# A change to a kernel

A Trainium2 kernel in raw Bass. Each change is traced through the code before it is run; then its result is given, and at the end why.

## The inputs

From the reference program:

~~~python
kernel_name = 'mk_lm_tower_d1_tok_ids256_r4_ca94a4'
~~~

The reference program's inputs, by name, type and shape:

~~~text
x: int32 [2, 1024]
L0_tok_embedding: float32 [32000, 64]
L0_tok_gates: float32 [32000]
L0_attn_ln_g: float32 [64]
L0_attn_ln_b: float32 [64]
L0_attn_w1: float32 [64, 64]
L0_attn_b1: float32 [64]
L0_attn_w2: float32 [64, 64]
L0_attn_b2: float32 [64]
L0_attn_w3: float32 [64, 64]
L0_attn_b3: float32 [64]
L0_attn_down_w: float32 [64, 128]
L0_attn_down_b: float32 [64]
L0_attn_hconv_w: float32 [64, 64, 3]
L0_attn_hconv_b: float32 [64]
L0_attn_f_inproj: float32 [2, 256, 64]
L0_attn_f_convw: float32 [2, 128, 4]
L0_attn_f_convb: float32 [2, 128]
L0_attn_f_xproj: float32 [2, 36, 128]
L0_attn_f_dtw: float32 [2, 128, 4]
L0_attn_f_dtb: float32 [2, 128]
L0_attn_f_Alog: float32 [2, 128, 16]
L0_attn_f_D: float32 [2, 128]
L0_attn_f_outw: float32 [2, 64, 128]
L0_attn_f_rms: float32 [2, 64]
L0_attn_b_inproj: float32 [2, 256, 64]
L0_attn_b_convw: float32 [2, 128, 4]
L0_attn_b_convb: float32 [2, 128]
L0_attn_b_xproj: float32 [2, 36, 128]
L0_attn_b_dtw: float32 [2, 128, 4]
L0_attn_b_dtb: float32 [2, 128]
L0_attn_b_Alog: float32 [2, 128, 16]
L0_attn_b_D: float32 [2, 128]
L0_attn_b_outw: float32 [2, 64, 128]
L0_attn_b_rms: float32 [2, 64]
L0_ffn_gate_w: float32 [64, 64]
L0_ffn_lattice_weights: float32 [64, 64, 64]
L0_ffn_out_w: float32 [64, 64]
L0_ffn_out_b: float32 [64]
L0_ffn_ln_g: float32 [64]
L0_ffn_ln_b: float32 [64]
~~~

## The kernel

This version passes the check below. Parts that the changes do not touch are left out, as marked.

~~~python
from contextlib import ExitStack
import concourse.bass as bass
from concourse import mybir
F32 = mybir.dt.float32
F32R = mybir.dt.float32r
I32 = mybir.dt.int32
U32 = mybir.dt.uint32
ALU = mybir.AluOpType
ACT = mybir.ActivationFunctionType
AX_X = mybir.AxisListType.X
P = 128
V, D = 32000, 64
NB, T = 2, 1024
J = T // P
NC = NB * J
HALF = NC // 2 * D
DI, NS, TAPS, RANK = 128, 16, 4, 4
GR = P // NS
NG = DI // GR
H = 512
BLOCKS = 4
STEPS = 2 * NG
E, TOPK = 64, 6
ES, DS = 16, 8
NE, ND = E // ES, D // DS
# ... lines 26 to 30 left out
WX, WZ, CW, XB, XC, X4, DTW = 0, 128, 256, 512, 640, 768, 896
RMS, CONVB, DTB, WPACK = 1024, 1025, 1026, 1027
RES = NG + 1
IDN, SUM, ONE, IOTA, CEPS, C1, CPACK = 0, 128, 256, 384, 448, 449, 450
SEL, SELE, SPACK = 0, 1024, 1536
# ... lines 36 to 52 stand in the diff
def step_no(unit, s):
    return 2 * STEPS * unit[0] + STEPS * unit[1] + s
def unit_no(unit):
    return 2 * unit[0] + unit[1]
def prep_no(unit, kind, k=0):
    i, b = unit
    if kind == K_MS:
        if isinstance(i, int) and unit == (0, 0):
            return k + 1
        i, b = (i, 0) if b else (i - 1, 1)
    first = 0 if b else 1
    at = {K_XI: 2 * k, K_Z: 2 * k + 1, K_DT: 4, K_DP: 4 + first + k, K_MS: 6 + first + k,
          K_BC: 8 + first + k}[kind]
    if isinstance(i, int) and (i, b) == (BLOCKS - 1, 1) and kind == K_BC:
        at -= 2
    return 2 + PER_BLOCK * i + 13 * b + at + 1
def x_at(i, b):
    return (NB * (i % 2) + b) * T
def x_no(slot, b, half):
    return 4 * slot + 2 * b + half + 1
# ... lines 73 to 75 left out
    first = until(s - 1) + 1 if s > -AHEAD else 0
    return [(u, t % STEPS) for t in range(first, until(s) + 1) for u in ((cur if t < STEPS else nxt),) if u is not None]
def run_slots(loop, slot, prepare, normalise, opening, close):
# ... lines 79 to 118 left out
    rest_of_block(BLOCKS - 1, True)
def tower_kernel(nc, ids, table, wpack, outw, res, consts, spack, mpack, rows, lattice, out):
    with ExitStack() as ctx:
        def sb(name, shape, dt=F32):
            return ctx.enter_context(nc.sbuf_tensor(name, shape, dt))
        def sem(name):
            return ctx.enter_context(nc.semaphore(name))
        stack = [sb(f"stack{b}", [P, 4 * T], F32R) for b in range(NB)]
# ... lines 127 to 133 stand in the diff
        reside = sb("reside", [P, BLOCKS * RES])
        alog = sb("alog", [P, BLOCKS * NG])
        neg_a = sb("neg_a", [P, BLOCKS * NG])
        last_h = sb("last_h", [P, NG])
        a_cur, a_next = sb("a_cur", [P, NG]), sb("a_next", [P, NG])
        wraw = sb("wraw", [P, WPACK])
        out_w = sb("out_w", [P, P])
        w_xi = sb("w_xi", [P, 2 * DI])
        w_z = sb("w_z", [D, DI])
        w_dt = sb("w_dt", [P, DI])
        skip = sb("skip", [P, DI])
# ... lines 145 to 160 left out
        xs = cut(2 * NB * T)
        after_xs = place[0]
        xn2 = cut(T + 4)
        scr_a, scr_b, scr_c, scr_r = cut(T), cut(T), cut(T), cut(T)
        dl, uu = cut(T), cut(T)
        xi, sz, brep, crep = [cut(T)], [cut(T)], [cut(T)], [cut(T)]
# ... lines 167 to 171 left out
        yz = [cut(H) for _ in range(2)]
# ... lines 173 to 176 left out
        o_a, o_b = ([cut(J * D) for _ in range(NB)] for _ in range(2))
# ... lines 178 to 182 left out
        c_cat, c_feat = [cut(T) for _ in range(NB)], [cut(T) for _ in range(NB)]
        c_a, c_b, c_rest, c_weighed, c_x = ([cut(J * D) for _ in range(NB)] for _ in range(5))
        assert place[0] <= after_spare
        c_mean = [hn[:, b * J * D:(b + 1) * J * D] for b in range(NB)]
        c_gate = [x2[:, b * J * D:(b + 1) * J * D] for b in range(NB)]
# ... lines 188 to 191 left out
        x_stack, gate_stack = stack[0][:, 0:2 * T], stack[0][:, 2 * T:4 * T]
# ... lines 193 to 208 left out
        w_in, outw_in, outw_zero, shifted = sem("w_in"), sem("outw_in"), sem("outw_zero"), sem("shifted")
# ... lines 210 to 216 left out
        xl_turned, xl_kept, x1_made, x1_kept = sem("xl_turned"), sem("xl_kept"), sem("x1_made"), sem("x1_kept")
        x1_again, x1_zero, x2_made, x2_kept, conv_made = sem("x1_again"), sem("x1_zero"), sem("x2_made"), sem("x2_kept"), sem("conv_made")
        a_capped, a_exp, a_neg, a_copied, a_fetched, xn_zero = sem("a_capped"), sem("a_exp"), sem("a_neg"), sem("a_copied"), sem("a_fetched"), sem("xn_zero")
        x_ready, x_squared, r_ready = sem("x_ready"), sem("x_squared"), sem("r_ready")
        xn_ready, w_scaled, xi_ready, z_ready = sem("xn_ready"), sem("w_scaled"), sem("xi_ready"), sem("z_ready")
        prep_mm, prep_read = sem("prep_mm"), sem("prep_read")
# ... lines 223 to 226 left out
        bx_done, scan_done, hc_done, hc_summed = sem("bx_done"), sem("scan_done"), sem("hc_done"), sem("hc_summed")
        skip_made, yz_done, out_mm = sem("skip_made"), sem("yz_done"), sem("out_mm")
        cat_act, cat_dve, down_made, down_step = sem("cat_act"), sem("cat_dve"), sem("down_made"), sem("down_step")
        q_turned, q_kept, y3_made = sem("q_turned"), sem("q_kept"), sem("y3_made")
        x3_turned, x3_kept, gate_made, gate_step = sem("x3_turned"), sem("x3_kept"), sem("gate_made"), sem("gate_step")
        gate_exp, rep_made, rep_kept = sem("gate_exp"), sem("rep_made"), sem("rep_kept")
        gate_turned, gate_high, gate_low = sem("gate_turned"), sem("gate_high"), sem("gate_low")
        x3_high, x3_low = sem("x3_high"), sem("x3_low")
# ... lines 235 to 243 left out
        made = 0
# ... lines 245 to 268 left out
        SPREADS = [part for m in sorted(SPREAD_AT) for part in SPREAD_AT[m]]
        REP_BANKS = 5
        def factors(m):
            b, n = divmod(m, NZB)
            ei, di = divmod(n, ND)
            after = max(SPREADS.index((b, NE + di)), SPREADS.index((b, ei))) + 1
            return xrep[di], srep[ei], 2 * after
        def products_until(eng, m):
            if sum(k < m for k in dve_z):
# ... lines 278 to 289 stand in the diff
                    eng.wait_ge(prep_read, prep_no(last, K_Z, 1))
                ops.tensor_tensor(xn2[0:D, 3:3 + T], xs[0:D, bass.ds(x_at(i, b), T)],
# ... lines 292 to 301 stand in the diff
        @block.sync
        def _(sp):
            sp.dma_start(idx_i[:, :], ids.rearrange("b (p j) -> p b j", j=J)).then_inc(ids_in, 16)
            sp.dma_start(cst[:, :], consts).then_inc(cst_in, 16)
# ... lines 306 to 309 left out
            sp.dma_start(wraw[:, :], wpack[0:P, :]).then_inc(w_in, 16)
            sp.dma_start(out_w[:, 0:D], outw[0:P, :]).then_inc(outw_in, 16)
# ... lines 312 to 314 left out
            def stack_up(unit, which):
                for k, (part, made, moved) in enumerate(((hi, hi_made, hi_moved), (lo, lo_made, lo_moved))):
                    sp.wait_ge(made, 2 * unit_no(unit) + which + 1)
                    for side in range(2):
                        cols = slice((2 * which + side) * T, (2 * which + side + 1) * T)
# ... lines 320 to 377 left out
        def _(act):
# ... lines 379 to 396 left out
            def opening(b, k):
# ... lines 398 to 404 left out
                if k == 13:
                    for half in range(2):
                        q = 2 * b + half
                        act.wait_ge(xl_turned, q + 1)
                        nc.scalar.activation(feat_t[0:D, q * H:(q + 1) * H], bank[half][0:D, :], ACT.Identity,
                                             bias=mix[0:D, LNB:LNB + 1], scale=mix[0:D, LNG:LNG + 1]) \
                            .then_inc(xl_kept, 1)
                if k == 15:
                    x1_v = x1p[0:D, b * (T + 2) + 1:b * (T + 2) + 1 + T].rearrange("p (t j) -> p j t", j=J)
                    for half in range(2):
                        act.wait_ge(x1_made, 2 * b + half + 1)
# ... lines 416 to 421 stand in the diff
                if s == 10:
                    act.wait_ge(x_ready, x_no(i, b, 1))
                    if not isinstance(i, int) or w > 0:
# ... lines 425 to 491 stand in the diff
                    act.wait_ge(dta_ready, step_no(unit, 0))
                    nc.scalar.copy(a_cur[:, :], a_next[:, :]).then_inc(a_copied, 1)
                    act.wait_ge(a_copied, unit[0] + 1)
                elif t == 0 and unit[1] == 0:
                    act.wait_ge(a_copied, 1)
                g = group_of(t % NG)
                n = step_no(unit, t)
                act.wait_ge(da_mm, n + 1)
                if not (isinstance(n, int) and n < DTA_RING):
                    act.wait_ge(scan_done, n + 1 - DTA_RING)
                nc.scalar.activation(dta[t % DTA_RING], da_bank[t % DA_RING][:, :], ACT.Exp,
                                     scale=a_cur[:, g:g + 1]).then_inc(dta_ready, 1)
# ... lines 504 to 510 stand in the diff
                if s == 1 and cur is not None and cur[1] == 0:
                    if prev is not None:
# ... lines 513 to 519 stand in the diff
            def close(b, k):
                if k == 0:
                    act.wait_ge(x_ready, x_no(BLOCKS + 1, b, 1))
                    act.wait_ge(prep_read, prep_no((BLOCKS - 1, 1), K_BC, 3))
                    nc.scalar.copy(c_cat[b][0:D, :], xs[0:D, x_at(0, b):x_at(0, b) + T]).then_inc(cat_act, 1)
                if k == 5:
                    square(2, b, c_a[b], c_b[b])
# ... lines 527 to 553 stand in the diff
                    nc.scalar.copy(c_feat[b][:, 0:H], bank[6 + b][:, :]).then_inc(lat_kept, 1)
                if k == 6:
                    square(4, b, c_a[b], c_b[b])
# ... lines 557 to 559 left out
            for products, closing, ends in FFN_STEPS:
                for b, part in (part for m in products for part in SPREAD_AT.get(m, ())):
                    dst = srep[part] if part < NE else xrep[part - NE]
# ... lines 563 to 577 left out
        def _(dve):
# ... lines 579 to 609 left out
            def opening(b, k):
# ... lines 611 to 666 left out
                if k == 17:
# ... lines 668 to 673 left out
                    back = nc.vector.tensor_copy(xs[0:D, (NB + b) * T:(NB + b + 1) * T],
                                                 xs[0:D, b * T:(b + 1) * T][:, ::-1])
                    if b == 1:
                        back.then_inc(x_ready, 4)
            def prepare(unit, s):
                i, b = unit
                w = unit_no(unit)
                if s == 0 and b == 0:
                    dve.wait_ge(w_in, 16 * i + 16)
                    nc.vector.scalar_tensor_tensor(
                        w_xi[:, :].rearrange("p (a d) -> p a d", a=2),
                        wraw[:, WX:WX + DI].unsqueeze(1).to_broadcast([P, 2, DI]), wraw[:, RMS:RMS + 1],
                        wraw[:, CW:CW + 2 * DI].rearrange("p (a d) -> p a d", a=2), ALU.mult, ALU.mult)
                    nc.vector.tensor_scalar(w_z[:, :], wraw[0:D, WZ:WZ + DI], wraw[0:D, RMS:RMS + 1], None,
# ... lines 688 to 695 stand in the diff
                    nc.vector.tensor_tensor(lo[:, :], uu if k else dl, hi[:, :].bitcast(F32), ALU.subtract) \
                        .then_inc(lo_made, 1)
            def normalise(unit, s):
                if isinstance(unit[0], int) and unit == (0, 0):
                    pool_share_of_norm(dve, nc.vector, unit, s)
            def finish(unit, half):
                i, b = unit
                cols = slice(half * H, (half + 1) * H)
# ... lines 704 to 710 stand in the diff
                if not (isinstance(n, int) and n < H_RING):
                    dve.wait_ge(hc_done, n + 1 - H_RING)
                if half == 1:
                    initial = last_h[:, k:k + 1]
                    dve.wait_ge(last_saved, 4 * unit_no(unit) + k // 4 + 1)
# ... lines 716 to 719 left out
                nc.vector.tensor_tensor_scan(hst[t % H_RING], dta[t % DTA_RING], u_bank[t % U_RING][:, :], initial,
                                             ALU.mult, ALU.add).then_inc(scan_done, 1)
# ... lines 722 to 745 left out
            def close(b, k):
# ... lines 747 to 773 left out
                if k == 9:
                    dve.wait_ge(down_step, d0 + 4)
                    nc.vector.tensor_tensor(tiles(c_b[b]), tiles(c_a[b]), row_of(R_LNB, J), ALU.add) \
                        .then_inc(down_step, 1)
                if k == 10:
                    dve.wait_ge(down_step, d0 + 5)
                    nc.vector.tensor_tensor(c_a[b], c_b[b], x2[:, mine], ALU.mult).then_inc(down_step, 1)
                if k == 14:
                    dve.wait_ge(y3_made, b + 1)
                    nc.vector.tensor_tensor(h[:, mine], h[:, mine], p_bank[:, :], ALU.add).then_inc(down_step, 1)
                if k == 15:
                    dve.wait_ge(down_step, d0 + 7)
                    centre(n + 1, b, h[:, mine], c_x[b])
                if k == 18:
# ... lines 788 to 799 stand in the diff
                    dve.wait_ge(gate_made, b + 1)
                    nc.vector.tensor_copy(c_gate[b], p_bank[:, :]).then_inc(gate_step, 1)
                    dve.wait_ge(gate_step, g0 + 1)
                    for c in range(J):
                        last = nc.vector.max(top[:, 8 * c:8 * c + 8], c_gate[b][:, c * D:(c + 1) * D])
                    last.then_inc(top_done, 1)
                if k == 26:
                    dve.wait_ge(top_done, b + 1)
                    nc.vector.tensor_tensor(tiles(c_mean[b]), tiles(c_gate[b]),
                                            top_v[:, :, 0:1].to_broadcast([P, J, D]), ALU.subtract) \
                        .then_inc(gate_step, 1)
# ... lines 811 to 813 left out
                    for c in range(J):
                        last = nc.vector.match_replace(c_rest[b][:, c * D:(c + 1) * D], top[:, 8 * c:8 * c + 8],
                                                       c_gate[b][:, c * D:(c + 1) * D], -BIG)
                    last.then_inc(gate_step, 1)
                if k == 27:
                    dve.wait_ge(gate_step, g0 + 4)
                    nc.vector.tensor_tensor(c_b[b], c_rest[b], c_gate[b], ALU.not_equal).then_inc(gate_step, 1)
                if k == 28:
                    dve.wait_ge(gate_step, g0 + 5)
                    dve.wait_ge(gate_exp, b + 1)
                    nc.vector.tensor_tensor(c_weighed[b], c_b[b], c_mean[b], ALU.mult).then_inc(gate_step, 1)
                    dve.wait_ge(gate_step, g0 + 6)
                    nc.vector.tensor_reduce(stat_of(b, 9), tiles(c_weighed[b]), AX_X, ALU.add).then_inc(gate_step, 1)
                if k == 29:
                    dve.wait_ge(gate_step, g0 + 7)
                    nc.vector.reciprocal(stat_of(b, 10), stat_of(b, 9)).then_inc(gate_step, 1)
# ... lines 830 to 842 stand in the diff
                if k == 0:
                    nc.vector.tensor_tensor(tiles(c_x[b]), tiles(c_x[b]), row_of(R_OUTB, J), ALU.add) \
                        .then_inc(end_step, 1)
                if k == 4:
                    dve.wait_ge(end_step, e0 + 1)
                    for half, src in enumerate((bank[6 + b], bank[5])):
                        cols = slice(half * HALF // 2, (half + 1) * HALF // 2)
                        dve.wait_ge(proj_made, 2 * b + half + 1)
                        nc.vector.tensor_tensor(c_rest[b][:, cols], c_x[b][:, cols], src[:, 0:HALF // 2], ALU.add) \
# ... lines 852 to 870 left out
            for products, closing, ends in FFN_STEPS:
                for m in products:
                    if m in dve_z:
                        x, scores, after = factors(m)
# ... lines 875 to 877 left out
                        nc.vector.tensor_tensor(zring[m % ZRING], x, scores, ALU.mult).then_inc(z_dve, 1)
# ... lines 879 to 882 left out
        @block.tensor
        def _(pe):
            ident = cst[:, IDN:IDN + P]
# ... lines 886 to 903 stand in the diff
                        pe.wait_ge(x1_again, 2)
                    for half in range(2):
                        q = 2 * b + half
                        pe.wait_ge(xl_kept, q + 1)
                        nc.tensor.matmul(bank[2 + half][0:D, :], mix[0:D, W1:W1 + D], feat_t[0:D, q * H:(q + 1) * H],
# ... lines 909 to 911 left out
                    for m in range(J):
                        c = J * b + m
                        last = nc.tensor.matmul(bank[4][:, m * D:(m + 1) * D], feat_t[0:D, c * P:(c + 1) * P],
                                                mix[0:D, W2:W2 + D], start=True, stop=True)
                    last.then_inc(x2_made, 1)
                if k == 16:
# ... lines 918 to 920 left out
                    for half in range(2):
                        first = b * (T + 2) + half * H
                        nc.tensor.matmul(bank[half][0:D, :], mix[:, HCONV:HCONV + D], x1p[:, first:first + H],
                                         start=True, stop=False)
# ... lines 925 to 933 stand in the diff
                    nc.tensor.matmul(dst, lhs, rhs, start=True, stop=False)
# ... lines 935 to 982 stand in the diff
                first = (2 * which + side) * T + half * H
                return nc.tensor.matmul(dst[:, :], sel[:, SEL + g * P:SEL + (g + 1) * P],
                                        stack[unit[1]][:, first:first + H], start=True, stop=True)
            def sum_states(unit, t0):
                half, k0 = divmod(t0, NG)
# ... lines 988 to 1025 stand in the diff
                    pe.wait_ge(outw_zero, 1)
                    pe.wait_ge(x_ready, 8)
# ... lines 1028 to 1042 stand in the diff
                    if t == 0:
                        pe.wait_ge(hi_moved, 64 * unit_no(unit) + 32)
                        pe.wait_ge(lo_moved, 64 * unit_no(unit) + 32)
                    if not (isinstance(n, int) and n < DA_RING):
                        pe.wait_ge(dta_ready, n + 1 - DA_RING)
                    spread_step(unit, 0, t, da_bank[t % DA_RING]).then_inc(da_mm, 1)
                if s >= 6 and s % 4 == 2 and cur is not None:
# ... lines 1050 to 1056 stand in the diff
            def close(b, k):
                if k == 1:
                    pe.wait_ge(cat_act, b + 1)
                    pe.wait_ge(cat_dve, b + 1)
                    if b == 0:
                        pe.wait_ge(prep_read, prep_no((BLOCKS - 1, 1), K_BC, 3))
                    else:
                        pe.wait_ge(gate_low, 2)
                    cat_v = c_cat[b].rearrange("p (t j) -> p j t", j=J)
                    for m in range(J):
                        last = nc.tensor.matmul(p_bank[:, m * D:(m + 1) * D], cat_v[:, m, :],
                                                mix[:, DOWN:DOWN + D], start=True, stop=True)
# ... lines 1069 to 1097 stand in the diff
                    if b:
                        pe.wait_ge(end_step, 3)
                    for half, dst in enumerate((bank[6 + b], bank[5])):
                        r_ = slice(half * D, (half + 1) * D)
                        for m in range(4):
                            last = nc.tensor.matmul(dst[:, m * D:(m + 1) * D], c_feat[b][r_, m * P:(m + 1) * P],
                                                    mix[r_, OUTW:OUTW + D], start=True, stop=True)
                        last.then_inc(proj_made, 1)
            run_slots(pe.Fori, slot, prepare, normalise, opening, close)
            def use_product(m):
# ... lines 1108 to 1112 left out
                for half in range(2):
                    last = nc.tensor.matmul(bank[6 + b][half * D:(half + 1) * D, :], lat[:, n * D:(n + 1) * D],
# ... lines 1115 to 1217 left out
~~~

## The check

Each version is built for the chip and then run in the instruction-level simulator with its race detector on. The run must end, and the outputs must be finite and agree with the reference within bounds. A version can fail by a data race, a semaphore race, a deadlock, NaN or inf, wrong values, a read of memory that it has not written, or a refusal by the build. The simulator fills memory that was never written with NaN and refuses most reads of bytes that still belong to an earlier tile.

## Change 1, to the kernel above

~~~diff
--- before.py
+++ after.py
@@ -36,17 +36,19 @@
 W1, W2, W3, DOWN, GATEW, OUTW, HCONV = 0, 64, 128, 192, 256, 320, 384
 LNG, LNB, B1, HB, MPACK = 512, 513, 514, 515, 516
 R_B2, R_DOWNB, R_LNG, R_LNB, R_B3, R_OUTB, R_FG, R_FB = range(8)
-DA_RING, U_RING, DTA_RING, HC_RING, H_RING = 2, 3, 8, 8, 8
+DA_RING, U_RING, DTA_RING, HC_RING, H_RING = 2, 4, 8, 8, 8
+U_AHEAD = 2
 AHEAD = 4
-LEAD = {5: 1, 6: 2, 7: 2, 8: 1, 15: 1, 16: 2, 17: 2, 18: 1}
+LEAD = {7: 1, 8: 2, 9: 2, 10: 1, 16: 1, 17: 2, 18: 2, 19: 1}
 CUT = 9
-CLOSE = 7
+CLOSE = 8
 PER_BLOCK = 25
 ARENA = 34000
 ZRING = 6
 END = 12
 OPEN, OPEN_LAG = 18, 6
-OPEN_AT, OPEN_LATE = {11: 12, 15: 13, 16: 14, 18: 15}, {7: 16, 8: 17}
+OPEN_AT, OPEN_LATE = {11: 12, 15: 13, 16: 14, 18: 15}, {8: 16, 9: 17}
+BC_AT = (21, 25, 27, 29)
 K_XI, K_Z, K_DT, K_DP, K_MS, K_BC = range(6)
 def group_of(k):
     return (k % 4) * 4 + k // 4
@@ -127,7 +129,7 @@
         hi, lo = sb("hi", [P, T], F32R), sb("lo", [P, T], F32R)
         sel = sb("sel", [P, SPACK], F32R)
         bank = [ctx.enter_context(nc.psum_tensor(f"bank{i}", [P, H], F32)) for i in range(8)]
-        da_bank, u_bank, y_bank, p_bank = bank[0:2], bank[2:5], bank[5:7], bank[7]
+        da_bank, u_bank, y_bank, p_bank = bank[0:2], bank[2:6], bank[6], bank[7]
         cst = sb("cst", [P, CPACK])
         mix = sb("mix", [P, MPACK])
         row = sb("row", [P, 8 * D])
@@ -278,12 +280,10 @@
                 eng.wait_ge(z_dve, sum(k < m for k in dve_z))
             if sum(k < m for k in pool_z):
                 eng.wait_ge(z_pool, sum(k < m for k in pool_z))
-        def second_bank(b, k):
-            return bank[5] if b or k > 16 else bank[6]
         def pool_share_of_norm(eng, ops, unit, s):
             i, b = unit
             w = unit_no(unit)
-            if s == 23:
+            if s == 24:
                 eng.wait_ge(r_ready, w + 1)
                 if not isinstance(i, int) or w > 0:
                     last = (i, 0) if b else (i - 1, 1)
@@ -292,10 +292,10 @@
                                   scr_r[0:D, :], ALU.mult).then_inc(xn_ready, 1)
         def pool_share(eng, ops, unit, s):
             b, w = unit[1], unit_no(unit)
-            if s == 18:
+            if s == 20:
                 eng.wait_ge(dt_log, w + 1)
                 ops.tensor_tensor(dl, dl, scr_c, ALU.add).then_inc(dt_made, 1)
-            if s == 20:
+            if s == 22:
                 eng.wait_ge(dt_made, w + 1)
                 ops.tensor_tensor(uu, dl, xi[b], ALU.mult).then_inc(u_made, 1)
         block = ctx.enter_context(nc.Block())
@@ -416,6 +416,10 @@
                         nc.scalar.activation(x1_v[:, 4 * half:4 * half + 4, :],
                                              bank[2 + half][0:D, :].rearrange("p (j t) -> p j t", j=4),
                                              ACT.Identity, bias=mix[0:D, B1:B1 + 1]).then_inc(x1_kept, 1)
+            def log_of_mean(unit, half):
+                act.wait_ge(prep_mm, prep_no(unit, K_MS, half))
+                nc.scalar.activation(scr_r[0:D, half * H:(half + 1) * H], p_bank[0:D, :], ACT.Ln,
+                                     bias=eps[0:D, :]).then_inc(prep_read, 1)
             def normalise(unit, s):
                 i, b = unit
                 w = unit_no(unit)
@@ -425,67 +429,67 @@
                         act.wait_ge(xn_ready, w)
                     nc.scalar.activation(scr_r[0:D, :], xs[0:D, bass.ds(x_at(i, b), T)], ACT.Square) \
                         .then_inc(x_squared, 1)
-                if s == 17:
-                    for half, src in enumerate((p_bank, y_bank[1])):
-                        act.wait_ge(prep_mm, prep_no(unit, K_MS, half))
-                        nc.scalar.activation(scr_r[0:D, half * H:(half + 1) * H], src[0:D, :], ACT.Ln,
-                                             bias=eps[0:D, :]).then_inc(prep_read, 1)
+                if s == 18 and isinstance(i, int) and w == 0:
+                    log_of_mean(unit, 0)
+                    log_of_mean(unit, 1)
+                if s == 19:
                     act.wait_ge(prep_read, prep_no(unit, K_MS, 1))
                     nc.scalar.activation(scr_r[0:D, :], scr_r[0:D, :], ACT.Exp, scale=-0.5).then_inc(r_ready, 1)
             def prepare(unit, s):
                 i, b = unit
                 w = unit_no(unit)
                 later = not (isinstance(i, int) and w < 2)
-                if s == 1:
-                    act.wait_ge(prep_mm, prep_no(unit, K_XI, 0))
-                    nc.scalar.activation(xi[b][:, 0:H], p_bank[:, :], ACT.Identity,
+                if s in (1, 5):
+                    half = s // 5
+                    if half and later:
+                        act.wait_ge(yz_done, 2 * w - 2)
+                    act.wait_ge(prep_mm, prep_no(unit, K_XI, half))
+                    nc.scalar.activation(xi[b][:, half * H:(half + 1) * H], p_bank[:, :], ACT.Identity,
                                          bias=wraw[:, CONVB:CONVB + 1]).then_inc(prep_read, 1)
-                if s == 2:
-                    act.wait_ge(prep_mm, prep_no(unit, K_Z, 0))
-                    nc.scalar.copy(sz[b][:, 0:H], y_bank[0][:, :]).then_inc(prep_read, 1)
-                if s == 5:
-                    if later:
-                        act.wait_ge(yz_done, 2 * w - 2)
-                    act.wait_ge(prep_mm, prep_no(unit, K_XI, 1))
-                    nc.scalar.activation(xi[b][:, H:2 * H], p_bank[:, :], ACT.Identity,
-                                         bias=wraw[:, CONVB:CONVB + 1]).then_inc(prep_read, 1)
-                    act.wait_ge(prep_mm, prep_no(unit, K_Z, 1))
-                    nc.scalar.copy(sz[b][:, H:2 * H], y_bank[0][:, :]).then_inc(prep_read, 1)
-                if s == 7:
-                    if b == 0:
-                        act.wait_ge(prep_mm, prep_no(unit, K_DT))
-                        nc.scalar.copy(w_dt[:, :], p_bank[:, 0:DI]).then_inc(prep_read, 1)
+                if s in (3, 9):
+                    half = s // 9
+                    act.wait_ge(prep_mm, prep_no(unit, K_Z, half))
+                    nc.scalar.copy(sz[b][:, half * H:(half + 1) * H], p_bank[:, :]).then_inc(prep_read, 1)
+                if s == 9:
                     act.wait_ge(prep_read, prep_no(unit, K_Z, 1))
                     nc.scalar.activation(xi[b], xi[b], ACT.Silu).then_inc(xi_ready, 1)
                     nc.scalar.activation(sz[b], sz[b], ACT.Silu).then_inc(z_ready, 1)
-                if s == 8 and b == 0 and not isinstance(i, int):
-                    nc.scalar.copy(a_next[:, :], neg_a[:, bass.ds(i * NG, NG)]).then_inc(a_fetched, 1)
-                if s in (12, 13):
-                    half = s - 12
-                    src = (p_bank, y_bank[1])[half]
+                if s == 11 and b == 0:
+                    act.wait_ge(prep_mm, prep_no(unit, K_DT))
+                    nc.scalar.copy(w_dt[:, :], p_bank[:, 0:DI]).then_inc(prep_read, 1)
+                    if not isinstance(i, int):
+                        nc.scalar.copy(a_next[:, :], neg_a[:, bass.ds(i * NG, NG)]).then_inc(a_fetched, 1)
+                if s in (13, 15):
+                    half = (s - 13) // 2
                     act.wait_ge(prep_mm, prep_no(unit, K_DP, half))
-                    nc.scalar.activation(scr_a[:, half * H:(half + 1) * H], src[:, :], ACT.Abs,
+                    nc.scalar.activation(scr_a[:, half * H:(half + 1) * H], p_bank[:, :], ACT.Abs,
                                          bias=wraw[:, DTB:DTB + 1]).then_inc(dt_abs, 1)
-                    nc.scalar.activation(dl[:, half * H:(half + 1) * H], src[:, :], ACT.Relu,
+                    nc.scalar.activation(dl[:, half * H:(half + 1) * H], p_bank[:, :], ACT.Relu,
                                          bias=wraw[:, DTB:DTB + 1]).then_inc(prep_read, 1)
-                if s == 14:
+                if s == 16:
                     act.wait_ge(dt_abs, 2 * w + 2)
                     nc.scalar.activation(scr_b[:, :], scr_a[:, :], ACT.Exp, scale=-1.0).then_inc(dt_exp, 1)
-                if s == 17:
+                if s == 18:
+                    after = None
+                    if not (isinstance(i, int) and unit == (BLOCKS - 1, 1)):
+                        after = (i + 1, 0) if b else (i, 1)
+                        log_of_mean(after, 0)
                     act.wait_ge(dt_exp, w + 1)
                     nc.scalar.activation(scr_c[:, :], scr_b[:, :], ACT.Ln, bias=one).then_inc(dt_log, 1)
-                if s in (21, 25):
-                    k = (s - 21) // 4
+                    if after is not None:
+                        log_of_mean(after, 1)
+                if s in (23, 26):
+                    k = (s - 23) // 3
                     act.wait_ge(u_made if k else dt_made, w + 1)
                     if k or not (isinstance(i, int) and w == 0):
                         act.wait_ge(hi_moved, 64 * w + 32 * k)
                         act.wait_ge(lo_made, 2 * w + k)
                     nc.scalar.copy(hi[:, :], uu if k else dl).then_inc(hi_made, 1)
-                if s in (24, 25, 27, 28):
-                    k = (24, 25, 27, 28).index(s)
-                    dst, src = ((brep[b], p_bank), (crep[b], y_bank[0]))[k % 2]
+                if s in BC_AT:
+                    k = BC_AT.index(s)
                     act.wait_ge(prep_mm, prep_no(unit, K_BC, k))
-                    nc.scalar.copy(dst[:, k // 2 * H:(k // 2 + 1) * H], src[:, :]).then_inc(prep_read, 1)
+                    nc.scalar.copy((brep, crep)[k % 2][b][:, k // 2 * H:(k // 2 + 1) * H], p_bank[:, :]) \
+                        .then_inc(prep_read, 1)
             def factor(unit, t):
                 if t == 0 and unit[1] == 0 and not isinstance(unit[0], int):
                     act.wait_ge(a_fetched, unit[0])
@@ -504,7 +508,7 @@
             def keep_out(unit, half):
                 i, b = unit
                 act.wait_ge(out_mm, 2 * unit_no(unit) + half + 1)
-                nc.scalar.copy(xs[0:D, bass.ds(x_at(i, b) + half * H, H)], y_bank[half][0:D, :]).then_inc(x_ready, 1)
+                nc.scalar.copy(xs[0:D, bass.ds(x_at(i, b) + half * H, H)], p_bank[0:D, :]).then_inc(x_ready, 1)
             def slot(cur, prev, nxt, s):
                 for unit, t in factor_steps(cur, nxt, s):
                     factor(unit, t)
@@ -513,7 +517,7 @@
                         act.wait_ge(hc_summed, step_no(cur, 0) - 4)
                     nc.scalar.activation(skip[:, :], cst[:, IDN:IDN + P], ACT.Copy,
                                          scale=reside[:, bass.ds(cur[0] * RES + NG, 1)]).then_inc(skip_made, 1)
-                if s == 22 and cur is not None:
+                if s == 23 and cur is not None:
                     keep_out(cur, 0)
                 if s == 6 and prev is not None:
                     keep_out(prev, 1)
@@ -527,27 +531,27 @@
                 if k == 7:
                     deviation(2, b)
                 if k == 12:
-                    for half, src in enumerate((p_bank, second_bank(b, k))):
+                    for half in range(2):
                         act.wait_ge(q_turned, 2 * b + half + 1)
-                        nc.scalar.copy(c_feat[b][0:D, half * H:(half + 1) * H], src[0:D, :]).then_inc(q_kept, 1)
+                        nc.scalar.copy(c_feat[b][0:D, half * H:(half + 1) * H], p_bank[0:D, :]).then_inc(q_kept, 1)
                 if k == 17:
                     square(3, b, c_x[b], c_mean[b])
                 if k == 19:
                     deviation(3, b)
-                if k == 22:
-                    for half, src in enumerate((p_bank, second_bank(b, k))):
-                        act.wait_ge(x3_turned, 2 * b + half + 1)
-                        nc.scalar.copy(c_feat[b][0:D, half * H:(half + 1) * H], src[0:D, :]).then_inc(x3_kept, 1)
-                        cols = slice((2 * b + half) * H, (2 * b + half + 1) * H)
-                        nc.scalar.copy(x_stack[0:D, cols], src[0:D, :]).then_inc(x3_high, 1)
+                if k in (21, 22):
+                    half = k - 21
+                    act.wait_ge(x3_turned, 2 * b + half + 1)
+                    cols = slice((2 * b + half) * H, (2 * b + half + 1) * H)
+                    nc.scalar.copy(c_feat[b][0:D, half * H:(half + 1) * H], p_bank[0:D, :]).then_inc(x3_kept, 1)
+                    nc.scalar.copy(x_stack[0:D, cols], p_bank[0:D, :]).then_inc(x3_high, 1)
                 if k == 27:
                     act.wait_ge(gate_step, 9 * b + 2)
                     nc.scalar.activation(c_mean[b], c_mean[b], ACT.Exp).then_inc(gate_exp, 1)
-                if k == 31:
-                    for half, src in enumerate((p_bank, second_bank(b, k))):
-                        act.wait_ge(gate_turned, 2 * b + half + 1)
-                        cols = slice((2 * b + half) * H, (2 * b + half + 1) * H)
-                        nc.scalar.copy(gate_stack[0:D, cols], src[0:D, :]).then_inc(gate_high, 1)
+                if k in (30, 31):
+                    half = k - 30
+                    act.wait_ge(gate_turned, 2 * b + half + 1)
+                    cols = slice((2 * b + half) * H, (2 * b + half + 1) * H)
+                    nc.scalar.copy(gate_stack[0:D, cols], p_bank[0:D, :]).then_inc(gate_high, 1)
             def end(b, k):
                 if k == 1:
                     act.wait_ge(z_used, NZB * (b + 1))
@@ -688,8 +692,8 @@
                                             ALU.mult).then_inc(w_scaled, 1)
                 if isinstance(i, int) and w == 0:
                     pool_share(dve, nc.vector, unit, s)
-                if s in (22, 26):
-                    k = (s - 22) // 4
+                if s in (24, 27):
+                    k = (s - 24) // 3
                     dve.wait_ge(hi_made, 2 * w + k + 1)
                     if k or not (isinstance(i, int) and w == 0):
                         dve.wait_ge(lo_moved, 64 * w + 32 * k)
@@ -704,7 +708,7 @@
                 dve.wait_ge(hc_summed, step_no(unit, NG * (half + 1)))
                 if half == 0:
                     dve.wait_ge(z_ready, unit_no(unit) + 1)
-                nc.vector.tensor_tensor(yz[half], y_bank[half][:, :], sz[b][:, cols], ALU.mult).then_inc(yz_done, 1)
+                nc.vector.tensor_tensor(yz[half], y_bank[:, :], sz[b][:, cols], ALU.mult).then_inc(yz_done, 1)
             def scan(unit, t):
                 half, k = divmod(t, NG)
                 n = step_no(unit, t)
@@ -788,12 +792,12 @@
                     sum_squares(n + 1, b, c_mean[b])
                 if k == 20:
                     scale(n + 1, b, c_x[b], c_x[b])
-                if k == 23:
-                    for half, src in enumerate((p_bank, second_bank(b, k))):
-                        cols = slice((2 * b + half) * H, (2 * b + half + 1) * H)
-                        dve.wait_ge(x3_high, 2 * b + half + 1)
-                        nc.vector.tensor_tensor(x_stack[D:2 * D, cols], src[0:D, :], x_stack[0:D, cols].bitcast(F32),
-                                                ALU.subtract).then_inc(x3_low, 1)
+                if k in (21, 23):
+                    half = (k - 21) // 2
+                    cols = slice((2 * b + half) * H, (2 * b + half + 1) * H)
+                    dve.wait_ge(x3_high, 2 * b + half + 1)
+                    nc.vector.tensor_tensor(x_stack[D:2 * D, cols], p_bank[0:D, :], x_stack[0:D, cols].bitcast(F32),
+                                            ALU.subtract).then_inc(x3_low, 1)
                 top = top8[:, b * J * 8:(b + 1) * J * 8]
                 top_v = top.rearrange("p (c k) -> p c k", k=8)
                 if k == 25:
@@ -830,13 +834,12 @@
                     dve.wait_ge(gate_step, g0 + 8)
                     nc.vector.tensor_tensor(tiles(c_gate[b]), tiles(c_weighed[b]), of_tile(stat_of(b, 10)),
                                             ALU.mult).then_inc(gate_step, 1)
-                if k == 32:
-                    for half, src in enumerate((p_bank, second_bank(b, k))):
-                        cols = slice((2 * b + half) * H, (2 * b + half + 1) * H)
-                        dve.wait_ge(gate_high, 2 * b + half + 1)
-                        nc.vector.tensor_tensor(gate_stack[D:2 * D, cols], src[0:D, :],
-                                                gate_stack[0:D, cols].bitcast(F32), ALU.subtract) \
-                            .then_inc(gate_low, 1)
+                if k in (30, 32):
+                    half = (k - 30) // 2
+                    cols = slice((2 * b + half) * H, (2 * b + half + 1) * H)
+                    dve.wait_ge(gate_high, 2 * b + half + 1)
+                    nc.vector.tensor_tensor(gate_stack[D:2 * D, cols], p_bank[0:D, :],
+                                            gate_stack[0:D, cols].bitcast(F32), ALU.subtract).then_inc(gate_low, 1)
             def end(b, k):
                 mine = slice(b * J * D, (b + 1) * J * D)
                 e0, n = 5 * b, 4
@@ -886,18 +889,18 @@
             pe.wait_ge(cst_in, 16)
             pe.wait_ge(mix_in, 16)
             pe.wait_ge(sel_done, 1)
-            def turn_batch(src, banks, made):
-                for half, dst in enumerate(banks):
-                    for m in range(4):
-                        c = 4 * half + m
-                        last = nc.tensor.transpose(dst[0:D, m * P:(m + 1) * P], src[:, c * D:(c + 1) * D], ident)
-                    last.then_inc(made, 1)
+            def turn(src, half, dst, made):
+                for m in range(4):
+                    c = 4 * half + m
+                    last = nc.tensor.transpose(dst[0:D, m * P:(m + 1) * P], src[:, c * D:(c + 1) * D], ident)
+                last.then_inc(made, 1)
             def opening(b, k):
                 if k == 12:
                     pe.wait_ge(ln_step[b], 10)
                     if b:
                         pe.wait_ge(x_ready, 2)
-                    turn_batch(o_b[b], bank[0:2], xl_turned)
+                    for half in range(2):
+                        turn(o_b[b], half, bank[half], xl_turned)
                 if k == 14:
                     if b:
                         pe.wait_ge(x1_kept, 2)
@@ -925,9 +928,9 @@
                         nc.tensor.matmul(bank[half][0:D, :], mix[0:D, HCONV + D:HCONV + 2 * D],
                                          x1p[0:D, first + 2:first + 2 + H], start=False, stop=True) \
                             .then_inc(conv_made, 1)
-            def product(n, dst, lhs, rhs, more=None, back=2):
-                if not (isinstance(n, int) and n <= back):
-                    pe.wait_ge(prep_read, n - back)
+            def product(n, dst, lhs, rhs, more=None):
+                if not (isinstance(n, int) and n == 1):
+                    pe.wait_ge(prep_read, n - 1)
                 if more is None:
                     nc.tensor.matmul(dst, lhs, rhs, start=True, stop=True).then_inc(prep_mm, 1)
                 else:
@@ -935,48 +938,46 @@
                     nc.tensor.matmul(dst, more[0], more[1], start=False, stop=True).then_inc(prep_mm, 1)
             def normalise(unit, s):
                 w = unit_no(unit)
-                if s in (13, 15):
-                    half = (s - 13) // 2
+                if s in (16, 18):
+                    half = (s - 16) // 2
                     pe.wait_ge(x_squared, w + 1)
-                    product(prep_no(unit, K_MS, half), (p_bank, y_bank[1])[half][:, :], cst[0:D, ONE:ONE + P],
+                    product(prep_no(unit, K_MS, half), p_bank[:, :], cst[0:D, ONE:ONE + P],
                             scr_r[0:D, half * H:(half + 1) * H])
             def prepare(unit, s):
                 i, b = unit
                 w = unit_no(unit)
+                before = (i, 0) if b else (i - 1, 1)
+                first = isinstance(i, int) and w == 0
                 if s == 0:
                     if b == 0:
                         pe.wait_ge(w_scaled, i + 1)
                     pe.wait_ge(xn_ready, w + 1)
                     pe.wait_ge(shifted, 16 * w + 16)
-                if s in (0, 3):
-                    half = s // 3
+                if s in (0, 4):
+                    half = s // 4
                     o = half * H
                     product(prep_no(unit, K_XI, half), p_bank[:, :], w_xi[:, 0:DI], xn2[:, o:o + H],
                             (w_xi[:, DI:2 * DI], xn2[:, o + 2:o + 2 + H]))
-                if s in (1, 4):
-                    half = (s - 1) // 3
+                if s in (2, 8):
+                    half = s // 8
                     o = half * H + 3
-                    product(prep_no(unit, K_Z, half), y_bank[0][:, :], w_z[:, :], xn2[0:D, o:o + H])
-                if s == 6 and b == 0:
+                    if half == 1 and not first:
+                        pe.wait_ge(x_ready, x_no(i + 1, b, 1))
+                    product(prep_no(unit, K_Z, half), p_bank[:, :], w_z[:, :], xn2[0:D, o:o + H])
+                if s == 10 and b == 0:
                     product(prep_no(unit, K_DT), p_bank[:, 0:DI], wraw[0:RANK, X4:X4 + DI],
                             wraw[0:RANK, DTW:DTW + DI])
-                if s in (11, 12):
-                    half = s - 11
+                if s in (12, 14):
+                    half = (s - 12) // 2
                     o = half * H
-                    if half == 0:
-                        pe.wait_ge(xi_ready, w + 1)
-                    elif not (isinstance(i, int) and w == 0):
-                        pe.wait_ge(x_ready, x_no(i + 1, b, 1))
-                    product(prep_no(unit, K_DP, half), (p_bank, y_bank[1])[half][:, :], w_dt[:, :],
-                            xi[b][:, o:o + H], back=1 if b == 0 and half == 0 else 2)
-                if s in (23, 24, 25, 27):
-                    k = (23, 24, 25, 27).index(s)
-                    o = k // 2 * H
-                    if k == 1 and not (isinstance(i, int) and w == 0):
-                        last = (i, 0) if b else (i - 1, 1)
-                        pe.wait_ge(x_ready, x_no(last[0] + 2, last[1], 0))
-                    product(prep_no(unit, K_BC, k), (p_bank, y_bank[0])[k % 2][:, :],
-                            wraw[:, XC:XC + P] if k % 2 else wraw[:, XB:XB + P], xi[b][:, o:o + H])
+                    pe.wait_ge(xi_ready, w + 1)
+                    product(prep_no(unit, K_DP, half), p_bank[:, :], w_dt[:, :], xi[b][:, o:o + H])
+                if s + 1 in BC_AT:
+                    k = BC_AT.index(s + 1)
+                    if k == 1 and not first:
+                        pe.wait_ge(x_ready, x_no(before[0] + 2, before[1], 0))
+                    product(prep_no(unit, K_BC, k), p_bank[:, :], wraw[:, XC:XC + P] if k % 2 else wraw[:, XB:XB + P],
+                            xi[b][:, k // 2 * H:(k // 2 + 1) * H])
             def spread_step(unit, which, t, dst):
                 half, k = divmod(t, NG)
                 side, g = divmod(group_of(k), NG // 2)
@@ -988,38 +989,38 @@
                 n = step_no(unit, t0 + 3)
                 pe.wait_ge(hc_done, n + 1)
                 if k0 == 0:
-                    if not (isinstance(unit[0], int) and unit_no(unit) == 0):
-                        last = (unit[0], 0) if unit[1] else (unit[0] - 1, 1)
-                        pe.wait_ge(x_ready, x_no(last[0] + 2, last[1], half))
-                    if isinstance(unit[0], int) and unit == (BLOCKS - 1, 1):
-                        pe.wait_ge(prep_read, prep_no(unit, K_BC, 3))
-                        if half == 1:
-                            pe.wait_ge(q_kept, 2)
-                    else:
-                        nxt = (unit[0] + 1, 0) if unit[1] else (unit[0], 1)
-                        kind = K_Z if half == 0 else K_DP if isinstance(nxt[0], int) and nxt == (BLOCKS - 1, 1) else K_MS
-                        after = nxt if kind != K_MS else (nxt[0] + 1, 0) if nxt[1] else (nxt[0], 1)
-                        pe.wait_ge(prep_read, prep_no(after, kind, 1))
+                    done = 2 * unit_no(unit) + half
+                    if not (isinstance(done, int) and done == 0):
+                        pe.wait_ge(yz_done, done)
                     if half == 0:
                         pe.wait_ge(z_ready, unit_no(unit) + 1)
                         pe.wait_ge(skip_made, unit[0] + 1)
                     for q in range(4):
-                        nc.tensor.matmul(y_bank[half][32 * q:32 * q + 32, :], skip[:, 32 * q:32 * q + 32],
+                        nc.tensor.matmul(y_bank[32 * q:32 * q + 32, :], skip[:, 32 * q:32 * q + 32],
                                          xi[unit[1]][:, half * H:(half + 1) * H], start=True, stop=False,
                                          tile_position=(0, 32 * q))
                 for k in range(k0, k0 + 4):
                     q, m = divmod(group_of(k), 4)
-                    last = nc.tensor.matmul(y_bank[half][32 * q:32 * q + 32, :],
+                    last = nc.tensor.matmul(y_bank[32 * q:32 * q + 32, :],
                                             cst[:, SUM + m * 32:SUM + (m + 1) * 32], hcr[(t0 + k - k0) % HC_RING],
                                             start=False, stop=(k0 == NG - 4), tile_position=(0, 32 * q))
                 last.then_inc(hc_summed, 4)
             def out_product(unit, half):
                 pe.wait_ge(yz_done, 2 * unit_no(unit) + half + 1)
-                if unit[1] == 0 and half == 0:
-                    pe.wait_ge(outw_in, 16 * unit[0] + 16)
-                nc.tensor.matmul(y_bank[half][:, :], cst[0:D, IDN:IDN + P],
+                i, b = unit
+                if isinstance(i, int) and i == BLOCKS - 1 and (b or half):
+                    pe.wait_ge(prep_read, prep_no(unit if b else (i, 1), K_BC, 3))
+                    if b and half:
+                        pe.wait_ge(gate_step, 1)
+                    elif b:
+                        pe.wait_ge(down_step, 7)
+                elif half:
+                    pe.wait_ge(prep_read, prep_no((i + 1, b), K_XI, 1))
+                else:
+                    pe.wait_ge(prep_read, prep_no((i + 1, 0) if b else (i, 1), K_BC, 0))
+                nc.tensor.matmul(p_bank[:, :], cst[0:D, IDN:IDN + P],
                                  xs[0:D, bass.ds(x_at(*unit) + half * H, H)], start=True, stop=False)
-                nc.tensor.matmul(y_bank[half][:, :], out_w[:, :], yz[half], start=False, stop=True) \
+                nc.tensor.matmul(p_bank[:, :], out_w[:, :], yz[half], start=False, stop=True) \
                     .then_inc(out_mm, 1)
             def slot(cur, prev, nxt, s):
                 if s == -AHEAD:
@@ -1028,15 +1029,14 @@
                     pe.wait_ge(x1_kept, 4)
                     pe.wait_ge(x1_again, 4)
                     pe.wait_ge(x2_kept, 2)
-                unit, t = (cur, s + 1) if s + 1 < STEPS else (nxt, 0)
-                if unit is not None and s + 1 >= 0:
+                unit, t = (cur, s + U_AHEAD) if s + U_AHEAD < STEPS else (nxt, s + U_AHEAD - STEPS)
+                if unit is not None and t >= 0:
                     n = step_no(unit, t)
                     if t == 0:
                         pe.wait_ge(hi_moved, 64 * unit_no(unit) + 64)
                         pe.wait_ge(lo_moved, 64 * unit_no(unit) + 64)
-                    back = U_RING if t >= U_RING else t + STEPS - (STEPS - 1 - (STEPS - 1 - t) % U_RING)
                     if not (isinstance(n, int) and n < U_RING):
-                        pe.wait_ge(scan_done, n + 1 - back)
+                        pe.wait_ge(scan_done, n + 1 - U_RING)
                     spread_step(unit, 1, t, u_bank[t % U_RING]).then_inc(u_mm, 1)
                 for unit, t in factor_steps(cur, nxt, s):
                     n = step_no(unit, t)
@@ -1050,7 +1050,7 @@
                     sum_states(cur, s - 6)
                 if s == 2 and prev is not None:
                     sum_states(prev, STEPS - 4)
-                if s == 21 and cur is not None:
+                if s == 22 and cur is not None:
                     out_product(cur, 0)
                 if s == 5 and prev is not None:
                     out_product(prev, 1)
@@ -1069,29 +1069,39 @@
                     last.then_inc(down_made, 1)
                 if k == 11:
                     pe.wait_ge(down_step, 7 * b + 6)
-                    turn_batch(c_a[b], (p_bank, second_bank(b, k)), q_turned)
+                    turn(c_a[b], 0, p_bank, q_turned)
+                if k == 12:
+                    pe.wait_ge(q_kept, 2 * b + 1)
+                    turn(c_a[b], 1, p_bank, q_turned)
                 if k == 13:
                     pe.wait_ge(q_kept, 2 * b + 2)
                     for m in range(J):
                         last = nc.tensor.matmul(p_bank[:, m * D:(m + 1) * D], c_feat[b][0:D, m * P:(m + 1) * P],
                                                 mix[0:D, W3:W3 + D], start=True, stop=True)
                     last.then_inc(y3_made, 1)
-                if k == 21:
+                if k == 20:
                     if b == 0:
                         pe.wait_ge(x_ready, x_no(BLOCKS + 1, 1, 0))
                     pe.wait_ge(ln_step[b], 20)
-                    turn_batch(c_x[b], (p_bank, second_bank(b, k)), x3_turned)
+                    turn(c_x[b], 0, p_bank, x3_turned)
+                if k == 22:
+                    pe.wait_ge(x3_low, 2 * b + 1)
+                    turn(c_x[b], 1, p_bank, x3_turned)
                 if k == 24:
                     pe.wait_ge(x3_kept, 2 * b + 2)
-                    pe.wait_ge(x3_low, 2 * b + 1)
+                    pe.wait_ge(x3_low, 2 * b + 2)
                     for m in range(J):
                         last = nc.tensor.matmul(p_bank[:, m * D:(m + 1) * D], c_feat[b][0:D, m * P:(m + 1) * P],
                                                 mix[0:D, GATEW:GATEW + D], start=True, stop=True)
                     last.then_inc(gate_made, 1)
                 if k == 30:
+                    if b == 0:
+                        pe.wait_ge(x_ready, x_no(BLOCKS + 1, 1, 1))
                     pe.wait_ge(gate_step, 9 * b + 9)
-                    pe.wait_ge(x3_low, 2 * b + 2)
-                    turn_batch(c_gate[b], (p_bank, second_bank(b, k)), gate_turned)
+                    turn(c_gate[b], 0, p_bank, gate_turned)
+                if k == 31:
+                    pe.wait_ge(gate_low, 2 * b + 1)
+                    turn(c_gate[b], 1, p_bank, gate_turned)
             def end(b, k):
                 if k == 3:
                     pe.wait_ge(lat_kept, b + 1)
~~~

### Trace

1. The hunks, in order.
 - Constants: `U_RING` 3→4, new `U_AHEAD = 2`, shifted `LEAD`, `CLOSE` 8, shifted `OPEN_LATE`, new `BC_AT`.
 - Banks: `u_bank` is banks 2..5, `y_bank` is bank 6 alone, `p_bank` stays bank 7.
 - `second_bank` goes. Pool shares move to slots 20, 22 and 24.
 - ACT: `log_of_mean` is added; `prepare` slots move and every product is read from `p_bank`; `keep_out` reads `p_bank` at 23 and 6; close steps split by half.
 - DVE: `lo` at 24 and 27, `finish` reads `y_bank`, x3/gate low parts are split.
 - PE: `turn` replaces `turn_batch`; `product` always waits for n-1; new slots; `sum_states` waits for `yz_done`; `out_product` gets new waits, goes to `p_bank`, and loses its `outw_in` wait; U ring distance; close steps.

2. U ring. Slot -2 issues t=0, slot -1 t=1, slot 0 t=2, slot 30 the next unit's t=0. Step n=4 waits `scan_done >= 1`, the last user of `u_bank[0]`. STEPS = 32 is a multiple of 4, so n%4 equals t%4 across units. At slot 14, n=16 waits for 13 scans, that is scan 12, already queued on DVE. This closes.

3. Are products numbered in issue order? For b=0, offsets are XI0 0, Z0 1, XI1 2, Z1 3, DT 4, DP 5-6, MS 7-8, BC 9-12. PE issues at 0, 2, 4, 8, 10, 12, 14, 16, 18, 20, 24, 26, 28. ACT reads at 1, 3, 5, 9, 11, 13, 15, 18, 18, 21, 25, 27, 29. For b=1 DT drops out and offsets are 13..24, matching `PER_BLOCK = 25`. Each product waits `prep_read >= n - 1`, so one bank suffices among them. Abs and Relu both read `p_bank` for DP; `prep_read` is on the second, and the Trainium skill's PSUM page calls the ScalarE queue strict FIFO.

4. Does MS deadlock? PE's MS1 at 18 waits for MS0's read; ACT at 18 reads MS0 before it waits for MS1. Unit (0,0) has numbers 1 and 2, read by `normalise` at 18; XI0 is number 3 and waits for 2. For the last unit `after` is None and BC shifts by -2, from 8 to 6, directly after DP1 at 5. This closes.

5. Out products inside `p_bank`. Half 0 at PE 22 waits for BC0's read (ACT 21); ACT keeps it at 23. BC1 at 24 waits `x_no(before[0] + 2, before[1], 0)`; for before=(0,0) that is 9, the first increment after the opening's 8. Half 1 at slot 5 waits for XI1's read; Z1 at 8 waits `x_no(i + 1, b, 1)`; for (1,0) that is 10, the output of (0,0) half 1. All uses are ordered.

6. `y_bank` alone. Half 0 groups are issued at 6, 10, 14, 18, half 1 at 22, 26, 30 and next slot 2. Before a first group PE waits `yz_done >= 2w + half`: for w=1, half 0 that is 2, both halves of unit 0 read; for half 1 it is 3. `finish` waits `hc_summed` for its 16 steps, and groups through t=15 are issued at 18. No cycle appears. The DVE slot of `finish` is left out.

7. Last block. Out of (3,0) half 1 waits for BC3 of (3,1). Out of (3,1) half 0 waits `down_step >= 7`, which follows the DVE read of the W3 product at k=14. Half 1 waits `gate_step >= 1`, the DVE copy of the gate product. PE's k=20 waits `x_ready` 23 and k=30 waits 24, which are those two outputs being kept. `run_slots` is left out, so the exact interleaving is not checked further.

8. Close halves. q: PE k=12 waits `q_kept` 2b+1 and ACT's k=12 copies half 0 before waiting for half 1. x3: ACT k=21 raises `x3_high`, DVE k=21 raises `x3_low`, PE k=22 waits for it. Gate: ACT k=30, DVE k=30, PE k=31 follow the same chain. Counts of two per b are unchanged, so the waits for 2b+2 still hold. This closes.

9. hi/lo: ACT 23 makes hi for dl, DVE 24 makes lo, ACT 26 waits `lo_made >= 2w + 1` and `hi_moved >= 64w + 32`, DVE 27 makes the second lo. PE's first U step at 30 waits 64w+64. Ordered.

10. `out_product` operands. It reads `out_w[:, :]`. Writers: `sp.dma_start(out_w[:, 0:D], outw[0:P, :]).then_inc(outw_in, 16)` for columns 0..63, and a zeroing behind `outw_zero`. PE waits `outw_zero >= 1` at slot -4. The removed lines were `if unit[1] == 0 and half == 0: pe.wait_ge(outw_in, 16 * unit[0] + 16)`: 16 for block 0, 32 for block 1, 64 for block 3. Does any new wait imply it?
 - `yz_done` comes from DVE multiplying `y_bank` by `sz`; neither depends on `out_w`.
 - `prep_read` orders readers of `p_bank`; its products use `wraw`, `w_xi`, `w_z`, `w_dt`, `xn2`, `xi`, `cst` and `scr_r`.
 - `w_scaled` is behind `w_in`, the semaphore of the `wraw` DMA. That DMA is issued on the same sync queue just before, but the Trainium skill's DMA page says that two DMAs through one queue are not ordered in completion, and that only the completion semaphore shows landed data.
 - `down_step` and `gate_step` concern the last block's closing arrays.
 None carries the `outw_in` threshold of a later block to that block's first product.

11. Could another PE line carry it? The slot -4 waits printed are `outw_zero`, `x_ready`, `x1_kept`, `x1_again`, `x2_kept`. The old threshold rises by 16 a block, which implies a reload for each block; the reload lines on sync are left out. Even for block 0 alone, the first `out_product((0, 0), 0)` at slot 22 reads bytes written by a DMA that no printed wait on `outw_in` orders with it. The time gap may make the values right, but it is no ordering.

12. Weighing. Bank consolidation, ring and product order hold under the printed waits. The missing `outw_in` wait leaves the DMA write of `out_w[:, 0:D]` and the PE read unordered in every block. The race detector should object on any schedule, unless a left-out line orders them indirectly. The forecast is a data race on `out_w` in SBUF.

Verdict before the run: it fails with a data race (chance of passing: 5 in 100).

### Result

The version failed with a data race.

~~~text
RaceCondition: Single-core race (core 0)
READ(out_w) without proper synchronization with prior op WRITE(out_w) that updates outw_in to 32, but this READ only waited on outw_in >= 16. The prior op is SDMA packets on HWDGE queue of SP (qSPDynamicHW) engines 0,1,2,3,4,5,6,7,8,9,10,11,12,13,14,15 (#37 on engine 0).
Prior Instruction I-156 :  SP DMACopy out=[dt.float32@out_w_set:[[128, 128], [1, 64]], R64[SP_bcreg0_lo:SP_bcreg0_hi]] in=[dt.float32@in_outw_set:R[SP_tmp_154][[64, 128], [1, 64]], R64[SP_bcreg0_lo:SP_bcreg0_hi]] queue=qSPDynamicHW mode=Copy oob_is_err=True cce_op=AluOpType.bypass single_packet=False ant_dge_precooked=True  update:S[outw_in]+=16
Current Instruction I-4025 :  PE Matmult out=[dt.float32@bank7_set:[[512, 128], [1, 512]]] in=[dt.float32@arena_set+23556:[[34000, 128], [1, 512]], dt.float32@out_w_set:[[128, 128], [1, 128]]] start_tensor_calc=False stop_tensor_calc=True tile_size=(128, 128) tile_position=(0, 0)  update:S[out_mm]++1
~~~

## Trying a fix

Step 10 found it: the `Matmult` into `bank7` reads `out_w` while the SP reload that takes `outw_in` to 32 is covered only to 16. The deleted `outw_in` wait in `out_product` supplied `16 * unit[0] + 16`, hence 32 for block 1.

~~~diff
--- before.py
+++ after.py
@@ -1009,4 +1009,6 @@
                 pe.wait_ge(yz_done, 2 * unit_no(unit) + half + 1)
                 i, b = unit
+                if b == 0 and half == 0:
+                    pe.wait_ge(outw_in, 16 * i + 16)
                 if isinstance(i, int) and i == BLOCKS - 1 and (b or half):
                     pe.wait_ge(prep_read, prep_no(unit if b else (i, 1), K_BC, 3))
~~~

The wait precedes each block's first read of `out_w`, and queue order covers that block's other three output products. Thresholds 16, 32, 48 and 64 match one load per block. A deadlock is unlikely, because the same wait stood at the same product before the change. The remaining risk is a second fault in the shifted close slots or the shared `p_bank`, whose driver `run_slots` is left out; the traced waits make that the smaller chance. Chance of passing: 87 in 100.

The patched version passed the check.

The pass confirms that the returned wait cures the fault in the simulator; the patched version was not run on a chip. It adds no order beyond what stood before the change and gives up no bank, ring or slot move. "One load per block" in the forecast leans on left-out reload lines; the message shows only the second load. The moved slots passed together, and none was tested alone.

## Why change 1 failed

What decides is that a wait protects only the operands whose accesses its semaphore orders. The new waits in `out_product` guard `p_bank`; the deleted `if unit[1] == 0 and half == 0:` guarded the weights that come in by DMA. By the Trainium skill's DMA page, only the full completion count shows that data has landed. Before the change, that line held each block's first product, and PE's order held the later ones.

With the read held only to a count of 16, a chip has the same hole: the matmul may take the previous block's weights or a partly landed matrix. How often that happens was not measured.

The trace in hindsight. The forecast of a data race on `out_w` was right. Step 10 decided it, by listing what the removed wait guarded and finding no replacement.

Step 12 is false in "unordered in every block": the message has the read behind a count of 16 and reports no race with the first load, so the first load was ordered and the reported gap starts at the second. Step 11 suggests that block 0's first product was unordered too, and that suggestion falls for the same reason. Its words stand: a time gap is no ordering, and "no printed wait" is true of waits on `outw_in`.

Steps 6, 7 and 11 leaned on left-out lines: the slot of `finish`, `run_slots`, and the reload. The message confirms that there is a reload, by showing a second load. The patched version, which differs from the failing one only by the wait, settles the doubts of steps 6 and 7 for the simulator.

To carry over. When a rewrite replaces the waits in front of an instruction, as here because its output bank changed, check each operand's waits too, above all those whose threshold grows with each reload, since a wait met by the first load does not cover the second.
